# Layer 0 attention: splitting each quad's operand load over two duos and rescheduling the zero-fill stores on the sync queue

A Trainium2 kernel in raw Bass, reviewed for correctness before it was run.

## The reference

~~~python
import numpy as np
import jax
import jax.numpy as jnp
def _softmax(x, axis=-1):
    return jax.nn.softmax(x, axis=axis)
def _gelu(x):
    return jax.nn.gelu(x, approximate=True)
def _silu(x):
    return jax.nn.silu(x)
def _sigmoid(x):
    return jax.nn.sigmoid(x)
def _layernorm(x, axis=-1, eps=1e-05):
    m = jnp.mean(x, axis=axis, keepdims=True)
    v = jnp.var(x, axis=axis, keepdims=True)
    return (x - m) / jnp.sqrt(v + eps)
def _scatter_add(tgt, idx, src, axis=0):
    return tgt.at[idx].add(src)
def _segment_sum(src, seg, n):
    return jax.ops.segment_sum(src, seg, n)
kernel_name = 'mk_recurrent_d2_jaxref_r8_fc92ab'
def setup_inputs(seed: int=0):
    np.random.seed(seed)
    _w = jnp.asarray
    def _L0_attn_setup():
        import jax, jax.numpy as jnp
        import numpy as np
        B, N, D, H = (2, 256, 128, 16)
        HD = D // H
        SCALING = (D / H) ** 0.5
        EPS = 1e-05
        key = jax.random.key(seed)
        k1, k2, k3 = jax.random.split(key, 3)
        return {'z': jax.random.normal(k1, (B, N, D), dtype=jnp.float32), 'ln_scale': jnp.ones((D,), dtype=jnp.float32), 'ln_bias': jnp.zeros((D,), dtype=jnp.float32), 'w_qkv': jax.random.normal(k2, (D, 3 * D), dtype=jnp.float32) * D ** (-0.5), 'w_proj': jax.random.normal(k3, (D, D), dtype=jnp.float32) * D ** (-0.5), 'b_proj': jnp.zeros((D,), dtype=jnp.float32)}
    _L0_attn_in = _L0_attn_setup()
    def _L0_ffn_setup():
        import jax, jax.numpy as jnp
        import numpy as np
        DIM = 128
        def _reference_tuple_inner(x, W_r, W_k, W_v, mu_r, mu_k):
            B, T, C = x.shape
            x_prev = jnp.concatenate([jnp.zeros((B, 1, C), x.dtype), x[:, :-1, :]], axis=1)
            xr = mu_r * x + (1.0 - mu_r) * x_prev
            xk = mu_k * x + (1.0 - mu_k) * x_prev
            r = jax.nn.sigmoid(jnp.einsum('btc,dc->btd', xr, W_r))
            k = jnp.einsum('btc,dc->btd', xk, W_k)
            k_act = jnp.square(jax.nn.relu(k))
            out = r * jnp.einsum('btc,dc->btd', k_act, W_v)
            new_state = x[:, -1, :]
            return (out, new_state)
        key = jax.random.key(seed)
        ks = jax.random.split(key, 6)
        B, T, C = (8, 256, DIM)
        x = jax.random.normal(ks[0], (B, T, C), dtype=jnp.float32)
        s = 1.0 / np.sqrt(C)
        W_r = jax.random.uniform(ks[1], (C, C), jnp.float32, -s, s)
        W_k = jax.random.uniform(ks[2], (C, C), jnp.float32, -s, s)
        W_v = jax.random.uniform(ks[3], (C, C), jnp.float32, -s, s)
        mu_r = jax.random.uniform(ks[4], (C,), jnp.float32)
        mu_k = jax.random.uniform(ks[5], (C,), jnp.float32)
        return {'x': x, 'W_r': W_r, 'W_k': W_k, 'W_v': W_v, 'mu_r': mu_r, 'mu_k': mu_k}
    _L0_ffn_in = _L0_ffn_setup()
    def _L1_attn_setup():
        import jax, jax.numpy as jnp
        import numpy as np
        N_HEAD = 16
        N_LANDMARKS = 64
        N_ITER = 6
        def _landmarks(t, nL):
            B, nh, T, hs = t.shape
            return t.reshape(B, nh, nL, T // nL, hs).mean(axis=3)
        def _iterative_inv(K, n_iter=N_ITER):
            I = jnp.eye(K.shape[-1], dtype=K.dtype)
            denom = jnp.max(jnp.sum(K, axis=-2), axis=-1)[..., None, None]
            V = K.swapaxes(-1, -2) / denom
            for _ in range(n_iter):
                KV = K @ V
                V = 0.25 * V @ (13.0 * I - KV @ (15.0 * I - KV @ (7.0 * I - KV)))
            return V
        key = jax.random.key(seed)
        k1, k2, k3 = jax.random.split(key, 3)
        B, T, C = (4, 512, 128)
        x = jax.random.normal(k1, (B, T, C), dtype=jnp.float32)
        W_attn = jax.random.normal(k2, (C, 3 * C), dtype=jnp.float32) * (1.0 / np.sqrt(C))
        W_proj = jax.random.normal(k3, (C, C), dtype=jnp.float32) * (1.0 / np.sqrt(C))
        return {'x': x, 'W_attn': W_attn, 'W_proj': W_proj}
    _L1_attn_in = _L1_attn_setup()
    def _L1_ffn_setup():
        import jax, jax.numpy as jnp
        import numpy as np
        E = 8
        K = 2
        CAP_RATIO = 1.05
        key = jax.random.key(seed)
        ks = jax.random.split(key, 4)
        B, S, D, H = (2, 256, 128, 512)
        x = jax.random.normal(ks[0], (B, S, D), jnp.float32)
        Wg = jax.random.normal(ks[1], (E, D), jnp.float32) * 0.02
        W1 = jax.random.normal(ks[2], (E, D, H), jnp.float32) * 0.02
        b1 = jnp.zeros((E, H), jnp.float32)
        W2 = jax.random.normal(ks[3], (E, H, D), jnp.float32) * 0.02
        b2 = jnp.zeros((E, D), jnp.float32)
        return {'x': x, 'Wg': Wg, 'W1': W1, 'b1': b1, 'W2': W2, 'b2': b2}
    _L1_ffn_in = _L1_ffn_setup()
    _d = {'L0_attn_z': _L0_attn_in['z'], 'L0_attn_ln_scale': _L0_attn_in['ln_scale'], 'L0_attn_ln_bias': _L0_attn_in['ln_bias'], 'L0_attn_w_qkv': _L0_attn_in['w_qkv'], 'L0_attn_w_proj': _L0_attn_in['w_proj'], 'L0_attn_b_proj': _L0_attn_in['b_proj'], 'L0_ffn_W_r': _L0_ffn_in['W_r'], 'L0_ffn_W_k': _L0_ffn_in['W_k'], 'L0_ffn_W_v': _L0_ffn_in['W_v'], 'L0_ffn_mu_r': _L0_ffn_in['mu_r'], 'L0_ffn_mu_k': _L0_ffn_in['mu_k'], 'L1_attn_W_attn': _L1_attn_in['W_attn'], 'L1_attn_W_proj': _L1_attn_in['W_proj'], 'L1_ffn_Wg': _L1_ffn_in['Wg'], 'L1_ffn_W1': _L1_ffn_in['W1'], 'L1_ffn_b1': _L1_ffn_in['b1'], 'L1_ffn_W2': _L1_ffn_in['W2'], 'L1_ffn_b2': _L1_ffn_in['b2']}
    _x0 = _d['L0_attn_z']
    _d['L0_attn_z'] = jax.random.normal(jax.random.fold_in(jax.random.key(seed), 1), (4, 1024, 128), dtype=_x0.dtype)
    del _x0
    return _d
def reference(L0_attn_z, L0_attn_ln_scale, L0_attn_ln_bias, L0_attn_w_qkv, L0_attn_w_proj, L0_attn_b_proj, L0_ffn_W_r, L0_ffn_W_k, L0_ffn_W_v, L0_ffn_mu_r, L0_ffn_mu_k, L1_attn_W_attn, L1_attn_W_proj, L1_ffn_Wg, L1_ffn_W1, L1_ffn_b1, L1_ffn_W2, L1_ffn_b2):
    def _L0_attn_ref(z, ln_scale, ln_bias, w_qkv, w_proj, b_proj):
        import jax, jax.numpy as jnp
        import numpy as np
        B, N, D, H = (2, 256, 128, 16)
        HD = D // H
        SCALING = (D / H) ** 0.5
        EPS = 1e-05
        b, n, d = z.shape
        mu = jnp.mean(z, axis=-1, keepdims=True)
        var = jnp.mean(jnp.square(z - mu), axis=-1, keepdims=True)
        zn = (z - mu) / jnp.sqrt(var + EPS) * ln_scale + ln_bias
        qkv = zn @ w_qkv
        qkv5 = qkv.reshape(b, n, H, HD, 3)
        q = jnp.transpose(qkv5[..., 0], (0, 2, 1, 3))
        k = jnp.transpose(qkv5[..., 1], (0, 2, 1, 3))
        v = jnp.transpose(qkv5[..., 2], (0, 2, 1, 3))
        scores = jnp.einsum('bhqd,bhkd->bhqk', q, k) / SCALING
        att = jax.nn.softmax(scores, axis=-1)
        out = jnp.einsum('bhal,bhlv->bhav', att, v)
        out = jnp.transpose(out, (0, 2, 1, 3)).reshape(b, n, d)
        out = out @ w_proj + b_proj
        return z + out
    def _L0_ffn_ref(x, W_r, W_k, W_v, mu_r, mu_k):
        import jax, jax.numpy as jnp
        import numpy as np
        DIM = 128
        def _reference_tuple_inner(x, W_r, W_k, W_v, mu_r, mu_k):
            B, T, C = x.shape
            x_prev = jnp.concatenate([jnp.zeros((B, 1, C), x.dtype), x[:, :-1, :]], axis=1)
            xr = mu_r * x + (1.0 - mu_r) * x_prev
            xk = mu_k * x + (1.0 - mu_k) * x_prev
            r = jax.nn.sigmoid(jnp.einsum('btc,dc->btd', xr, W_r))
            k = jnp.einsum('btc,dc->btd', xk, W_k)
            k_act = jnp.square(jax.nn.relu(k))
            out = r * jnp.einsum('btc,dc->btd', k_act, W_v)
            new_state = x[:, -1, :]
            return (out, new_state)
        return _reference_tuple_inner(x, W_r, W_k, W_v, mu_r, mu_k)[0]
    def _L1_attn_ref(x, W_attn, W_proj):
        import jax, jax.numpy as jnp
        import numpy as np
        N_HEAD = 16
        N_LANDMARKS = 64
        N_ITER = 6
        def _landmarks(t, nL):
            B, nh, T, hs = t.shape
            return t.reshape(B, nh, nL, T // nL, hs).mean(axis=3)
        def _iterative_inv(K, n_iter=N_ITER):
            I = jnp.eye(K.shape[-1], dtype=K.dtype)
            denom = jnp.max(jnp.sum(K, axis=-2), axis=-1)[..., None, None]
            V = K.swapaxes(-1, -2) / denom
            for _ in range(n_iter):
                KV = K @ V
                V = 0.25 * V @ (13.0 * I - KV @ (15.0 * I - KV @ (7.0 * I - KV)))
            return V
        B, T, C = x.shape
        nh, nL = (N_HEAD, N_LANDMARKS)
        hs = C // nh
        qkv = x @ W_attn
        q, k, v = jnp.split(qkv, 3, axis=-1)
        def heads(t):
            return t.reshape(B, T, nh, hs).transpose(0, 2, 1, 3)
        q, k, v = (heads(q), heads(k), heads(v))
        q_l = _landmarks(q, nL)
        k_l = _landmarks(k, nL)
        L = jax.nn.softmax(jnp.einsum('bhtd,bhld->bhtl', q, k_l), axis=-1)
        P = _iterative_inv(jax.nn.softmax(jnp.einsum('bhld,bhmd->bhlm', q_l, k_l), axis=-1))
        N = jax.nn.softmax(jnp.einsum('bhld,bhtd->bhlt', q_l, k), axis=-1)
        y = L @ (P @ (N @ v))
        y = y.transpose(0, 2, 1, 3).reshape(B, T, C)
        return y @ W_proj
    def _L1_ffn_ref(x, Wg, W1, b1, W2, b2):
        import jax, jax.numpy as jnp
        import numpy as np
        E = 8
        K = 2
        CAP_RATIO = 1.05
        B, S, D = x.shape
        T = B * S
        xf = x.reshape(T, D)
        gates = jax.nn.softmax(xf @ Wg.T, axis=-1)
        topw, topi = jax.lax.top_k(gates, K)
        C = int(round(K * T * CAP_RATIO / E))
        e_ord = topi.T.reshape(-1)
        tok_ord = jnp.tile(jnp.arange(T), K)
        oh = jax.nn.one_hot(e_ord, E, dtype=jnp.int32)
        cnt = jnp.take_along_axis(jnp.cumsum(oh, 0) - oh, e_ord[:, None], 1)[:, 0]
        within = cnt < C
        pos = jnp.where(within, cnt, C)
        x_disp = xf[tok_ord]
        buf = jnp.zeros((E, C + 1, D), xf.dtype).at[e_ord, pos].add(x_disp)[:, :C]
        h = jax.nn.gelu(jnp.einsum('ecd,edh->ech', buf, W1) + b1[:, None, :], approximate=False)
        y = jnp.einsum('ech,ehd->ecd', h, W2) + b2[:, None, :]
        y_ord = y[e_ord, jnp.minimum(pos, C - 1)] * within[:, None].astype(y.dtype)
        y_tk = y_ord.reshape(K, T, D).transpose(1, 0, 2)
        cw = topw * within.reshape(K, T).T.astype(topw.dtype)
        out = jnp.einsum('tk,tkd->td', cw, y_tk)
        return out.reshape(B, S, D)
    x = L0_attn_z
    xn = _layernorm(x, axis=-1)
    s = _L0_attn_ref(xn, L0_attn_ln_scale, L0_attn_ln_bias, L0_attn_w_qkv, L0_attn_w_proj, L0_attn_b_proj)
    g = _silu(_L0_ffn_ref(xn, L0_ffn_W_r, L0_ffn_W_k, L0_ffn_W_v, L0_ffn_mu_r, L0_ffn_mu_k))
    x = x + s * g
    xn = _layernorm(x, axis=-1)
    s = _L1_attn_ref(xn, L1_attn_W_attn, L1_attn_W_proj)
    g = _silu(_L1_ffn_ref(xn, L1_ffn_Wg, L1_ffn_W1, L1_ffn_b1, L1_ffn_W2, L1_ffn_b2))
    x = x + s * g
    return x
_drawn_inputs = setup_inputs
def setup_inputs(seed=0):
    import zlib
    import numpy as np
    out = dict(_drawn_inputs(seed))
    spreads = {'L0_attn_ln_scale': (1.0, 0.6),
     'L0_attn_ln_bias': (0.0, 0.8),
     'L0_attn_b_proj': (0.0, 0.8),
     'L1_ffn_b1': (0.0, 0.8),
     'L1_ffn_b2': (0.0, 0.8)}
    factors = {'L0_attn_w_qkv': 8.0,
     'L0_attn_w_proj': 8.0,
     'L0_ffn_W_r': 6.143,
     'L0_ffn_mu_r': 8.0,
     'L1_attn_W_attn': 8.0,
     'L1_attn_W_proj': 8.0,
     'L1_ffn_Wg': 8.0,
     'L1_ffn_W1': 8.0,
     'L1_ffn_W2': 8.0}
    for name, (base, spread) in spreads.items():
        noise = np.random.default_rng([zlib.crc32(name.encode()), seed]).standard_normal(out[name].shape)
        drawn = base * np.exp(spread * noise) if base else spread * noise
        out[name] = jnp.asarray(drawn.astype(out[name].dtype))
    for name, factor in factors.items():
        out[name] = (out[name] * factor).astype(out[name].dtype)
    return out
~~~

## The kernel before

This version passed the check below.

Parts that the change does not touch are left out, as marked.

~~~python
import concourse.bass as bass
from concourse import mybir
from contextlib import ExitStack
F32 = mybir.dt.float32
BF16 = mybir.dt.bfloat16
I32 = mybir.dt.int32
ALU = mybir.AluOpType
ACT = mybir.ActivationFunctionType
AX = mybir.AxisListType
P = 128
B, T, D, H, HD = 4, 1024, 128, 16, 8
NT = B * T // P
TB = T // P
EPS = 1e-5
ATT_SCALE = float(HD) ** -0.5
NPART = 3
ROWS = NPART * NPART * HD
KROWS = 96
XROWS = ROWS + NPART
HQ = 4
QUADS = B * H // HQ
LM = 64
PAIRS = H // 2
NPAIR = B * PAIRS
E, TOPK = 8, 2
CAP = int(round(TOPK * B * T * 1.05 / E))
ENTRIES = TOPK * B * T
XT = -(-CAP // P)
LASTROWS = CAP - (XT - 1) * P
HID = 512
HC = HID // P
ROW = D + 2
BANK = 512
# ... lines 34 to 48 left out
def make(nc, ctx, ins):
# ... lines 50 to 53 left out
    g.sb = lambda name, shape, dt=F32: ctx.enter_context(nc.sbuf_tensor(name, shape, dt))
    sems = {}
    def sem(name):
        if name not in sems:
            sems[name] = nc.alloc_semaphore(name=name)
# ... lines 59 to 64 left out
    def release():
        while cleared:
            nc.release_semaphore(cleared.pop())
    g.sem, g.clear, g.release = sem, clear, release
    g.dram = lambda name, shape, dt=F32: nc.dram_tensor(name, shape, dt, kind="Internal").ap()
    g.ps = ctx.enter_context(nc.psum_tensor("psum", [P, 8 * BANK], F32))
    g.bank = lambda k, n=1: g.ps[:, k * BANK:(k + n) * BANK]
    g.X = g.sb("x_res", [P, NT, D])
    g.XNW = g.sb("x_norm", [P, NT, ROW])
    g.XN = g.XNW[:, :, 0:D]
    g.G = g.sb("gate_or_attn", [P, NT, D])
    g.ident = g.sb("ident", [P, P])
    g.wqkv0 = g.sb("wqkv0", [P, 3, P])
    g.wproj0 = g.sb("wproj0", [P, P])
    g.wr2 = [g.sb(f"wr{i}", [P, P]) for i in range(2)]
    g.wk2 = [g.sb(f"wk{i}", [P, P]) for i in range(2)]
    g.wvT = g.sb("wvT", [P, P])
    g.wqkv1 = g.sb("wqkv1", [P, 3 * P])
    g.wproj1 = g.sb("wproj1", [P, P])
    g.wgT = g.sb("wgT", [P, E])
    g.b1T = g.sb("b1T", [P, E * HC])
    g.cols = g.sb("cols", [P, 8])
    g.bproj = g.sb("bproj", [P, P])
    g.eps_pow = g.sb("eps_pow", [P, TB])
    g.mask4 = g.sb("mask4", [P, 4])
    g.headmask = g.sb("headmask", [P, H])
    g.q_ops = g.dram("q_ops", [QUADS, HQ, NPART, HD, T], BF16)
    g.k_ops = g.dram("k_ops", [QUADS, HQ, 2 * NPART - 1, HD, T], BF16)
    g.v_ops = g.dram("v_ops", [QUADS, P, HQ, TB * 2 * HD])
    g.av_out = g.dram("av_out", [QUADS, HQ, 2 * HD, T])
    g.x_disp = g.dram("x_disp", [E * CAP + ENTRIES, ROW])
    g.y_tok = g.dram("y_tok", [ENTRIES + 2 * XT * P, D])
    g.recs = g.dram("recs", [B, H, T])
    g.q1_keep = g.dram("q1_keep", [B, P, T])
    return g
def rows_times(nc, dst, lhs, rhs):
    n = rhs.shape[1]
    for t in range(TB):
        last = nc.tensor.matmul(dst[:, t * n:(t + 1) * n], lhs[:, t * P:(t + 1) * P], rhs, start=True, stop=True)
    return last
def wide(nc, dst, lhs, rhs):
    for j in range(T // BANK):
        last = nc.tensor.matmul(dst[:, j * BANK:(j + 1) * BANK], lhs, rhs[:, j * BANK:(j + 1) * BANK],
                                start=True, stop=True)
    return last
def fold(link, nc, tmp, dst, src, op):
    n = src.shape[1]
    link(nc.gpsimd.tensor_tensor(tmp[:, 0:n, 0:4], src[:, :, 0:4], src[:, :, 4:8], op))
    link(nc.gpsimd.tensor_tensor(tmp[:, 0:n, 4:6], tmp[:, 0:n, 0:2], tmp[:, 0:n, 2:4], op))
    link(nc.gpsimd.tensor_tensor(dst.unsqueeze(2), tmp[:, 0:n, 4:5], tmp[:, 0:n, 5:6], op))
ITERS = 6
COUNTS = 2
AHEAD = 12
GR = 8
NG = NPAIR // GR
SLOTS = 3
DUOS = 2 * QUADS
MROWS = 64
MAXES = 2 * TB
ITEMS = MAXES + 1
LATE = 2
T_GROUP = 5
LEAD = ITEMS + LATE - 2 * T_GROUP
EARLY = 1
RECS = B - 1
PROJECT_AT = (0, 1, 2, 3)
E_RING = 12
DISP_ROW = CAP * ROW // 5
DISP_PIECES = -(-DISP_ROW // 2048)
PIECES = DISP_PIECES + ENTRIES * D // P // 2048
LOADS0 = 16 * (4 * NPART + 1)
STORED = (48, 48, 32)
def project(g, dst, oT, which=range(TB)):
    for t in which:
        last = g.nc.tensor.matmul(dst[:, t * P:(t + 1) * P], oT[:, t * P:(t + 1) * P], g.wproj0[:, :],
                                  start=True, stop=True)
    return last
def layer0_inputs(g):
    nc, sem = g.nc, g.sem
    g.tiles0 = ExitStack()
    keep = lambda name, shape, dt=F32: g.tiles0.enter_context(nc.sbuf_tensor(name, shape, dt))
    g.q0 = [keep(f"b_q{c}", [KROWS, HQ, T], BF16) for c in range(SLOTS)]
    g.k0 = [keep(f"b_k{c}", [KROWS, HQ, T], BF16) for c in range(SLOTS)]
    g.qo = [keep(f"b_qo{c}", [P, HQ // 2, T], BF16) for c in range(SLOTS)]
    g.ko = [keep(f"b_ko{c}", [P, HQ // 2, T], BF16) for c in range(SLOTS)]
    g.v0 = [keep(f"b_v{c}", [P, HQ * P + 2 * HD]) for c in range(SLOTS)]
    part = [[keep(f"a_{c}{i}", [P, T], BF16) for i in range(NPART)] for c in "qk"]
    vs = keep("a_vs", [P, H, TB, 2 * HD])
    g.mx = keep("b_mx", [P, 2, 2, TB, 2])
    with ExitStack() as mem:
        sb = lambda name, shape, dt=F32: mem.enter_context(nc.sbuf_tensor(name, shape, dt))
        st = sb("a_stats", [P, B, TB, 6])
        mv = sb("a_mean_var", [P, B, TB, 2])
        v8 = sb("a_v8", [P, B, TB])
        rstd = sb("a_rstd", [P, B, TB])
        t8 = sb("a_t8", [P, B, TB])
        r28 = sb("a_r28", [P, B, TB])
        znb = sb("a_znb", [P, TB, D])
        xnT = sb("a_xnT", [P, T + 1])
        znT = sb("a_znT", [P, T])
        res = [sb(f"a_res{c}", [P, T]) for c in "qk"]
        rg = sb("a_rg", [P, T])
        ka = sb("a_ka", [P, T])
        kaT = sb("a_kaT", [P, T])
        pr = sb("a_pr", [P, T])
        sg = sb("a_sg", [P, T])
    raw, wrkv = pr[:, 0:3 * D], sg[:, 0:3 * D].rearrange("p (i d) -> p i d", i=3)
    wg, b1raw = sg[0:E, 3 * D:4 * D], sg[0:E * HC, 4 * D:5 * D]
    D0, D1, D2, D3 = (g.bank(2 * i, 2) for i in range(4))
    tiles = lambda ap: ap.rearrange("p (n c) -> p n c", c=P)
    with nc.Block() as block:
        @block.vector
        def _(dve):
            def stats(b):
                dve.wait_ge(sem(f"a_x{b}"), 16)
                for t in range(TB):
                    nc.vector.bn_stats(st[:, b, t, :], g.X[:, b * TB + t, :]).then_inc(sem("a_stats"), 1)
                dve.wait_ge(sem("a_stats"), (b + 1) * TB)
                for t in range(TB):
                    nc.vector.bn_aggr(mv[:, b, t, :], st[:, b, t, :]).then_inc(sem("a_moments"), 1)
                dve.wait_ge(sem("a_moments"), (b + 1) * TB)
                nc.vector.tensor_scalar(v8[:, b, :], mv[:, b, :, 1], EPS, None, ALU.add).then_inc(sem("a_var"), 1)
            def xn(b):
                dve.wait_ge(sem("a_rstd"), b + 1)
                for t in range(TB):
                    nc.vector.tensor_scalar(g.XN[:, b * TB + t, :], g.X[:, b * TB + t, :], mv[:, b, t, 0:1],
                                            rstd[:, b, t:t + 1], ALU.subtract, ALU.mult).then_inc(sem("a_xn"), 1)
            def zn(b):
                dve.wait_ge(sem("a_xn"), (b + 1) * TB)
                dve.wait_ge(sem("a_r28"), b + 1)
                if b >= 1:
                    dve.wait_ge(sem("a_zT_ps"), b)
                for t in range(TB):
# ... lines 198 to 236 left out
            for b in range(B):
# ... lines 238 to 260 left out
                nc.vector.tensor_tensor(g.G[:, b * TB:(b + 1) * TB, :], tiles(pr[:, :]), tiles(sg[:, :]), ALU.mult)\
                  .then_inc(sem("a_gate"), 1)
            for c in range(SLOTS):
                nc.vector.memset(g.v0[c][:, HQ * P:], 0.0).then_inc(sem("b_rows_set"), 1)
        @block.gpsimd
        def _(pool):
# ... lines 267 to 280 left out
            for b in range(B):
# ... lines 282 to 288 left out
                if b == 1:
                    pool.wait_ge(sem("a_r28"), 2)
                    for c in range(SLOTS):
                        nc.gpsimd.memset(g.k0[c][64:KROWS, :, :].rearrange("p h t -> p (h t)").bitcast(F32),
                                         1.0 + 0x3F80 / 2 ** 23).then_inc(sem("b_ones"), 1)
# ... lines 294 to 386 left out
                    dst = D1[:, t * P:(t + 1) * P]
                    nc.tensor.matmul(dst, now[:, t * P:(t + 1) * P], g.wr2[0][:, :], start=True, stop=False)
                    last = nc.tensor.matmul(dst, before[:, t * P:(t + 1) * P], g.wr2[1][:, :], start=False, stop=True)
                last.then_inc(sem("a_r"), 1)
                if b + 1 < B:
                    transposed_x(b + 1)
                else:
                    pe.wait_ge(sem("b_loaded0"), LOADS0)
                    pe.wait_ge(sem("a_vs"), B)
                    first_maxima(0, 1)
                pe.wait_ge(sem("a_kact"), b + 1)
                pe.wait_ge(sem("a_res"), 2 * b + 2)
                rows_times(nc, D3, kaT, g.wvT[:, :]).then_inc(sem("a_kv"), 1)
                if b + 1 < B:
                    transposed_z(b + 1)
                else:
                    pe.wait_ge(sem("a_sigr"), B)
                    first_maxima(1, FIRST)
        @block.sync
        def _(sp):
            xin = g.x_in.rearrange("b (n p) d -> p (b n) d", p=P)
            def load_x(b):
                sp.dma_start(g.X[:, b * TB:(b + 1) * TB, :], xin[:, b * TB:(b + 1) * TB, :]).then_inc(sem(f"a_x{b}"), 16)
            load_x(0)
            for i, w in enumerate((g.W_r, g.W_k, g.W_v)):
                sp.dma_start(wrkv[:, i, :], w[:, :]).then_inc(sem("w_loaded"), 16)
            sp.dma_start(wg, g.Wg[:, :]).then_inc(sem("w_loaded"), 16)
            sp.dma_start(b1raw, g.b1.rearrange("e (c p) -> (e c) p", p=P)).then_inc(sem("w_loaded"), 16)
            for i, v in enumerate((g.ln_scale, g.ln_bias, g.mu_r, g.mu_k)):
                sp.dma_start(g.cols[:, i:i + 1], v.rearrange("(p a) -> p a", a=1))\
                  .then_inc(sem("w_loaded"), 16)
            sp.dma_start(raw, g.w_qkv[:, :]).then_inc(sem("w_loaded"), 16)
            for b in range(1, B):
                load_x(b)
            sp.dma_start(g.wproj0[:, :], g.w_proj[:, :]).then_inc(sem("setup_moved"), 16)
            sp.dma_start(g.wqkv1[:, :], g.W_attn[:, :]).then_inc(sem("setup_moved"), 16)
            sp.dma_start(g.wproj1[:, :], g.W_proj[:, :]).then_inc(sem("setup_moved"), 16)
            sp.dma_start(g.bproj[:, :], g.b_proj.rearrange("(a n) -> a n", a=1).broadcast_to([P, D]))\
              .then_inc(sem("setup_moved"), 16)
            for b in range(B):
                quads = slice(b * (H // HQ), (b + 1) * (H // HQ))
                for i in range(NPART):
                    sp.wait_ge(sem(f"a_part{i + 1}"), 2 * b + 2)
                    for j, ops, slots in ((0, g.q_ops, (i,)), (1, g.k_ops, (i, i + NPART) if i + 1 < NPART else (i,))):
                        for slot in slots:
                            sp.dma_start(ops[quads, :, slot, :, :].rearrange("q h d t -> (q h) d t"), part[j][i][:, :])\
                              .then_inc(sem(f"a_stored{i}"), 16)
                    if i == 0:
                        sp.wait_ge(sem("a_vs"), b + 1)
                        sp.wait_ge(sem("a_const"), 2)
                        sp.dma_start(g.v_ops[quads, :, :, :].rearrange("q p h n -> p q h n"),
                                     vs[:, :, :, :].rearrange("p (q h) n c -> p q h (n c)", q=H // HQ))\
                          .then_inc(sem("a_v_stored"), 16)
                if b == 1:
                    wait_for_parts(g, sp, 0)
                    sp.wait_ge(sem("b_ones"), SLOTS)
                    load_quad(g, sp, 0, 0)
            sp.wait_ge(sem("setup_moved"), 16 * 4)
def wait_for_parts(g, sp, b):
    for i in range(NPART):
        sp.wait_ge(g.sem(f"a_stored{i}"), STORED[i] * (b + 1))
    sp.wait_ge(g.sem("a_v_stored"), 16 * (b + 1))
def load_quad(g, sp, quad, c):
    def moved(dst, src):
        sp.dma_start(dst, src).then_inc(g.sem(f"b_loaded{c}"), 16)
    for m in range(NPART):
        lo = NPART * HD * ((m + 2) % NPART)
        n = min(NPART * HD, MROWS - lo) // HD
        flat = "h i d t -> (i d) h t"
        moved(g.q0[c][lo:lo + NPART * HD, :, :], g.q_ops[quad, :, :, :, :].rearrange(flat))
        moved(g.k0[c][lo:lo + NPART * HD, :, :], g.k_ops[quad, :, m:m + NPART, :, :].rearrange(flat))
        odd = slice(MROWS + lo, MROWS + lo + n * HD)
        moved(g.qo[c][odd, :, :], g.q_ops[quad, 1:HQ:2, 0:n, :, :].rearrange(flat))
        moved(g.ko[c][odd, :, :], g.k_ops[quad, 1:HQ:2, m:m + n, :, :].rearrange(flat))
    moved(g.v0[c][:, 0:HQ * P], g.v_ops[quad, :, :, :].rearrange("p h n -> p (h n)"))
FIRST = 5
def maxima_scores(g, q, k, qo, ko, n, p, i):
    t, keys = slice(i // 2 * P, i // 2 * P + P), slice(i % 2 * BANK, i % 2 * BANK + BANK)
    g.nc.tensor.matmul(g.bank(2 * (n % 2)), q[0:MROWS, 2 * p, t], k[0:MROWS, 2 * p, keys], start=True, stop=True)
    return g.nc.tensor.matmul(g.bank(2 * (n % 2) + 1), qo[MROWS:P, p, t], ko[MROWS:P, p, keys], start=True, stop=True)
def max_items():
    seq = []
    for d in range(DUOS):
        for i in range(MAXES):
            if i == LATE and d:
                seq.append((d - 1, None))
            seq.append((d, i))
    return seq + [(DUOS - 1, None)]
def layer0_attention(g):
    nc, sem = g.nc, g.sem
    with ExitStack() as mem:
        sb = lambda name, shape, dt=F32: mem.enter_context(nc.sbuf_tensor(name, shape, dt))
        ex = sb("b_exp_ring", [P, E_RING, BANK])
        acc = sb("b_acc", [P, 2, BANK])
        m = sb("b_m", [P, 2, MAXES])
        neg_rest = sb("b_neg_rest", [MAXES, P])
        neg = sb("b_neg", [MAXES, NPART, P], BF16)
        zeros = sb("b_zeros", [P, 2048])
        dens = sb("d_dens", [P, RECS, P])
        num = sb("d_num", [P, T])
        den = sb("d_den", [P, T])
        oT = sb("d_oT", [P, EARLY, T])
        sm = sb("d_small", [P, 5, TB])
    t1, xc = (ap[:, :].rearrange("p (n d) -> p n d", d=D) for ap in (num, den))
    g.tiles0.close()
    q, k, v, qo, ko, mx = g.q0, g.k0, g.v0, g.qo, g.ko, g.mx
    s8, mu8, ss8, v8, rstd8 = (sm[:, i, :] for i in range(5))
    S = g.bank(0, 2)
    tiles = lambda ap: ap.rearrange("p (n c) -> p n c", c=P)
    AV = g.bank(4)
    seq = max_items()
    through = lambda kb: 2 * (kb + 1) + (kb >= T_GROUP)
    upto = lambda d, kb: min(len(seq), ITEMS * (d + 1) - 1 + LEAD + through(kb))
    with nc.Block() as block:
        @block.vector
        def _(dve):
            def item(n):
                d, i = seq[n]
                dve.wait_ge(sem("b_max_scores"), n + 1)
                if i is not None:
                    pair = g.bank(2 * (n % 2), 2).rearrange("p (h x) -> p h x", h=2)
                    nc.vector.reduce_max(mx[:, d % 2, :, i // 2, i % 2], pair, AX.X).then_inc(sem("b_max_done"), 1)
                    if i == MAXES - 1:
                        dve.wait_ge(sem("b_max_done"), n + 1)
                        nc.vector.reduce_max(m[:, d % 2, :], mx[:, d % 2, :, :, :].rearrange("p h t a -> p (h t) a"),
                                             AX.X).then_inc(sem("b_m"), 1)
                    return
                mT = g.bank(2 * (n % 2))[0:MAXES, 0:P]
                if d:
                    dve.wait_ge(sem("b_m_loaded"), 16 * NPART * d)
                nc.vector.tensor_scalar(neg[:, 0, :], mT, -1.0, None, ALU.mult).then_inc(sem("b_first"), 1)
                dve.wait_ge(sem("b_first"), d + 1)
                nc.vector.scalar_tensor_tensor(neg_rest[:, :], mT, -1.0, neg[:, 0, :], ALU.mult, ALU.subtract)\
                  .then_inc(sem("b_max_done"), 1)
            for n in range(FIRST, upto(0, -1)):
                item(n)
            for d in range(DUOS):
                for n in range(upto(d, -1), upto(d, TB - 1)):
                    item(n)
                b = d // 8 - 1
                if 0 <= b < RECS and d % 8 == 3:
                    dve.wait_ge(sem("d_dens"), 16 * (b + 1))
                    nc.vector.reciprocal(dens[:, b, :], dens[:, b, :]).then_inc(sem("d_recs"), 1)
                if 0 <= b < EARLY and d % 8 == 7:
                    dve.wait_ge(sem("d_loaded"), 32 * (b + 1))
                    nc.vector.tensor_tensor(oT[:, b, :], num[:, :], den[:, :], ALU.mult).then_inc(sem("d_oT"), 1)
# ... lines 533 to 550 left out
        def _(act):
            def evacuate(d):
                act.wait_ge(sem("b_av"), TB * (d + 1))
                if d >= 2:
                    act.wait_ge(sem(f"b_stored{d % 2}"), 16 * 4 * (d // 2))
                act.activation(acc[:, d % 2, :], AV, ACT.Copy).then_inc(sem("b_acc"), 1)
            for d in range(DUOS):
                for u in range(4 * TB):
                    n = 4 * TB * d + u
                    act.wait_ge(sem("b_scores"), n + 1)
                    if n >= E_RING:
                        act.wait_ge(sem("b_av"), (n - E_RING) // 4 + 1)
                    act.activation(ex[:, n % E_RING, :], g.bank(5 + n % 3), ACT.Exp, scale=ATT_SCALE)\
                       .then_inc(sem("b_exp_done"), 1)
                    if u == 3 and d:
                        evacuate(d - 1)
            evacuate(DUOS - 1)
        @block.tensor
        def _(pe):
            def item(n):
                d, i = seq[n]
                s, p = d // 2 % SLOTS, d % 2
                if i == 0 and p == 0 and d:
                    pe.wait_ge(sem(f"b_loaded{s}"), LOADS0 * (d // 2 // SLOTS + 1))
                if n >= 2:
                    pe.wait_ge(sem("b_max_done"), n - 1)
# ... lines 577 to 582 left out
            def times_v(group):
                d, kb = group // TB, group % TB
                s, p = d // 2 % SLOTS, d % 2
                pe.wait_ge(sem("b_exp_done"), 4 * (group + 1))
                if kb == 0 and d:
                    pe.wait_ge(sem("b_acc"), d)
                for i in range(4):
                    at_v = (2 * p + i // 2) * P + kb * 2 * HD
                    last = nc.tensor.matmul(AV[32 * i:32 * i + 32, :], v[s][:, at_v:at_v + 32],
                                            ex[:, (4 * group + i) % E_RING, :], start=(kb == 0), stop=(kb == TB - 1))
                last.then_inc(sem("b_av"), 1)
            def project_piece(piece):
                if piece == 0:
# ... lines 596 to 598 left out
                project(g, S, oT[:, 0, :], range(piece * n, (piece + 1) * n)).then_inc(sem("d_s"), 1)
            pe.wait_ge(sem("b_rows_set"), SLOTS)
            for n in range(FIRST, upto(0, -1)):
                item(n)
            for d in range(DUOS):
                s, p = d // 2 % SLOTS, d % 2
                pe.wait_ge(sem("b_m_loaded"), 16 * NPART * (d + 1))
                for kb in range(TB):
                    if d == DUOS - 1 and kb in PROJECT_AT:
                        project_piece(PROJECT_AT.index(kb))
                    for i in range(4):
                        n, h, half = 4 * (TB * d + kb) + i, 2 * p + i // 2, i % 2
                        if n >= 3:
                            pe.wait_ge(sem("b_exp_done"), n - 2)
                        nc.tensor.matmul(g.bank(5 + n % 3), k[s][0:XROWS, h, kb * P:(kb + 1) * P],
                                         q[s][0:XROWS, h, half * BANK:(half + 1) * BANK],
                                         start=True, stop=True).then_inc(sem("b_scores"), 1)
                        if i == 2 and d + kb:
                            times_v(TB * d + kb - 1)
                    for n in range(upto(d, kb - 1), upto(d, kb)):
# ... lines 619 to 621 left out
        def _(pool):
            nc.gpsimd.memset(zeros[:, :], 0.0).then_inc(sem("b_zeros"), 1)
            def parts(d):
                pool.wait_ge(sem("b_max_done"), seq.index((d, None)) + 1)
                nc.gpsimd.tensor_copy(neg[:, 1, :], neg_rest[:, :]).then_inc(sem("b_second"), 1)
                pool.wait_ge(sem("b_second"), d + 1)
# ... lines 628 to 637 left out
                  .then_inc(sem("d_recs_kept"), 16)
            def load_values(b):
                pool.wait_ge(sem("d_recs_kept"), 16 * (b + 1))
                if b < EARLY:
                    if b:
                        pool.wait_ge(sem("d_oT"), b)
                    src = g.av_out[b * 4:b * 4 + 4, :, 0:HD, :].rearrange("q h d t -> (q h) d t")
                    pool.dma_start(num[:, :], src).then_inc(sem("d_loaded"), 16)
                    src = g.recs[b:b + 1, :, :].rearrange("a h t -> (a h) t").unsqueeze(1).broadcast_to([H, HD, T])
                    pool.dma_start(den[:, :], src).then_inc(sem("d_loaded"), 16)
            def biased(b):
                xn = g.XN[:, b * TB:(b + 1) * TB, :]
                nc.gpsimd.tensor_tensor(xn, xn, g.bproj[:, :].unsqueeze(1).broadcast_to([P, TB, D]), ALU.add)\
                      .then_inc(sem("d_biased"), 1)
            for d in range(DUOS):
                parts(d)
                if 1 <= d <= B:
                    biased(d - 1)
                b = d // 8 - 1
                if 0 <= b < RECS and d % 8 == 3:
                    load_sums(b)
                if 0 <= b < RECS and d % 8 == 5:
                    store_reciprocals(b)
                if 0 <= b < RECS and d % 8 == 6:
                    load_values(b)
            for b in range(EARLY):
                pool.wait_ge(sem("d_var"), b + 1)
                nc.gpsimd.tensor_tensor(rstd8, v8, g.eps_pow[:, :], ALU.pow).then_inc(sem("d_rstd"), 1)
        @block.sync
        def _(sp):
            def store_maxima(d):
                for i in range(NPART):
                    if i == 0:
                        sp.wait_ge(sem("b_max_done"), seq.index((d, None)) + 1)
                    else:
                        sp.wait_ge(sem(("b_second", "b_third")[i - 1]), d + 1)
                    dst = q[d // 2 % SLOTS][ROWS + i:ROWS + i + 1, 2 * (d % 2):2 * (d % 2) + 2, :]
                    sp.dma_start(dst.rearrange("r h (t x) -> r (h t) x", x=P), neg[:, i, :])\
                      .then_inc(sem("b_m_loaded"), 16)
            def store_values(d):
                sp.wait_ge(sem("b_acc"), d + 1)
                for i in range(4):
                    dst = g.av_out[d // 2, 2 * (d % 2) + i // 2, :, i % 2 * BANK:(i % 2 + 1) * BANK]
                    sp.dma_start(dst, acc[32 * i:32 * i + 2 * HD, d % 2, :]).then_inc(sem(f"b_stored{d % 2}"), 16)
            disp = g.x_disp[0:E * CAP, :].rearrange("(q r) d -> q (r d)", q=E * 5)
            kept = g.y_tok[0:ENTRIES, :].rearrange("(q r) d -> q (r d)", q=P)
            def zero(piece):
                i = 2048 * piece
                if piece < DISP_PIECES:
                    n = min(2048, DISP_ROW - i)
                    sp.dma_start(disp[:, i:i + n], zeros[0:E * 5, 0:n]).then_inc(sem("disp_zeroed"), 16)
                else:
                    i -= 2048 * DISP_PIECES
                    sp.dma_start(kept[:, i:i + 2048], zeros[:, :]).then_inc(sem("disp_zeroed"), 16)
            for c in range(1, SLOTS):
                load_quad(g, sp, c, c)
            store_maxima(0)
            sp.wait_ge(sem("b_zeros"), 1)
            for d in range(DUOS):
                if d + 1 < DUOS:
                    store_maxima(d + 1)
                store_values(d)
                if d < PIECES:
                    zero(d)
                if d % 2 and d // 2 + SLOTS < QUADS:
                    sp.wait_ge(sem("b_av"), TB * (d + 1))
                    wait_for_parts(g, sp, (d // 2 + SLOTS) // 4)
                    load_quad(g, sp, d // 2 + SLOTS, d // 2 % SLOTS)
            for s in range(2):
                sp.wait_ge(sem(f"b_stored{s}"), 16 * 4 * QUADS)
            sp.wait_ge(sem("disp_zeroed"), 16 * PIECES)
def heads_of(ap, mask, n):
    return ap.unsqueeze(1).broadcast_to([P, H, n]), over_last(mask, n)
COUPLES = ((0, 2), (1, 3), (4, 6), (5, 7))
NC = len(COUPLES)
VL = D + E
def layer0_outputs(g):
    nc, sem = g.nc, g.sem
    g.LG = g.sb("logits", [P, NT, E])
    g.KS = g.sb("k_softmax", [P, NPAIR, LM])
    g.NV = g.sb("nv", [P, NPAIR, HD])
    g.KL = g.sb("kl_sums", [P, B, LM])
    g.CW = g.sb("choice_weight", [P, TOPK, NT])
    g.gates = g.sb("r_gates", [P, NT, E])
    g.gx = g.sb("r_gx", [P, NT, E])
    g.oh = g.sb("r_onehot", [P, TOPK, NT, E])
    g.rsum = g.sb("r_sum", [P, NT])
    g.fold = g.sb("r_fold", [P, TOPK * NT, 6])
    g.idx = g.sb("r_idx", [P, TOPK, NT])
    g.upper = g.sb("r_upper", [P, P])
    g.ones = g.sb("r_ones", [P, P])
    g.iint = g.sb("r_iota_int", [P, E + TOPK * NT], I32)
    g.iof = g.sb("r_iota", [P, E + TOPK * NT])
    with ExitStack() as mem:
        sb = lambda name, shape, dt=F32: mem.enter_context(nc.sbuf_tensor(name, shape, dt))
        dens = sb("c_dens", [P, P])
        num = sb("c_num", [P, T])
        den = sb("c_den", [P, T])
        oT = sb("c_oT", [P, T])
        sm = sb("c_small", [P, 8, TB])
        t1 = sb("c_t1", [P, TB, D])
        xc = sb("c_xc", [P, TB, D])
        xT = sb("c_xT", [P, T])
        xsum = sb("c_xsum", [P, LM])
        qT = sb("c_qT", [P, T])
        kT = sb("c_kT", [P, T])
        vl = sb("c_vl", [P, TB, VL])
        wvl = sb("c_wvl", [P, VL])
        kl = sb("c_kl", [P, LM])
        qlm = sb("c_qlm", [P, HQ, LM])
        kx = sb("c_kx", [P, HQ, 2, LM])
        ke = sb("c_ke", [P, PAIRS, LM])
        en = sb("c_en", [P, 2, T])
        enT = sb("c_enT", [P, TB, H * LM])
        nvT = sb("c_nvT", [P, 4, LM])
        nm = sb("c_nm", [P, PAIRS])
        nden = sb("c_nden", [P, PAIRS])
        nrec = sb("c_nrec", [P, PAIRS])
    D0, D3, D1, D2 = (g.bank(2 * i, 2) for i in range(4))
    s8, mu8, ss8, v8, rstd8, kmx, ksum, krec = (sm[:, i, :] for i in range(8))
    tiles = lambda ap: ap.rearrange("p (n c) -> p n c", c=P)
    QSUM, KSUM = D0[:, 0:LM], D0[:, LM:2 * LM]
    KPS = g.bank(4, 4).rearrange("p (j x) -> p j x", j=4)[:, :, 0:2 * LM].rearrange("p j (r n) -> p j r n", r=2)
    NVPS = D0[:, 0:4 * LM].rearrange("p (i n) -> p i n", i=4)
    NVT = lambda r: D0[:, BANK + r * P:BANK + (r + 1) * P]
    vl_at = lambda t: slice((1 + t // 3) * BANK + t % 3 * VL, (1 + t // 3) * BANK + (t % 3 + 1) * VL)
    strip = lambda p: slice(32 * (p // 2), 32 * (p // 2) + 32)
    landmarks = lambda p: qlm[strip(p), 2 * (p % 2):2 * (p % 2) + 2, :].rearrange("p h n -> p (h n)")
    place = lambda p: next(2 * c + pair.index(p) for c, pair in enumerate(COUPLES) if p in pair)
    mine = lambda n: slice(n * TB, (n + 1) * TB)
    with nc.Block() as block:
        @block.vector
        def _(dve):
# ... lines 771 to 828 left out
            def batch(b):
# ... lines 830 to 840 left out
                for c in range(NC):
# ... lines 842 to 847 left out
                    else:
                        for part in ((0,), (1, 2), (3, 4), (5,))[c]:
                            router(part)
                    if b == 0 and c == 0:
                        dve.wait_ge(sem("c_dens"), 16)
                        nc.vector.reciprocal(dens[:, :], dens[:, :]).then_inc(sem("c_recs"), 1)
# ... lines 854 to 909 left out
        def _(act):
            def batch(b):
# ... lines 912 to 932 left out
                for c in range(NC):
# ... lines 934 to 942 left out
                    transposed_out(c, 0)
                    if c == 0 and b == B - 1:
                        act.wait_ge(sem("r_gx"), 1)
                        act.activation(g.gates[:, :, :], g.gx[:, :, :], ACT.Exp).then_inc(sem("r_exp"), 1)
# ... lines 947 to 955 left out
        def _(pe):
# ... lines 957 to 964 left out
            def batch(b):
# ... lines 966 to 996 left out
                def transposed(c, s):
# ... lines 998 to 1003 left out
                    if c == 0:
                        pe.wait_ge(sem("c_v"), 2 * (b + 1))
                        if s and b + 1 < B:
                            pe.wait_ge(sem("c_t1"), b + 2 - EARLY)
                    for t in range(TB):
# ... lines 1009 to 1073 left out
STEPS = 4
TURNS = NT // STEPS
SPAN = STEPS * P
# ... lines 1077 to 1086 left out
def inverse_and_routing(g):
# ... lines 1088 to 1095 left out
    ZW = LM + HD
    with ExitStack() as mem:
        sb = lambda name, shape, dt=F32: mem.enter_context(nc.sbuf_tensor(name, shape, dt))
        AZ = sb("i_az", [P, NPAIR, ZW])
        X = sb("i_x", [P, NPAIR, LM])
# ... lines 1101 to 1106 left out
    PR = 3 * NG
# ... lines 1108 to 1286 left out
def layer1_attention(g):
# ... lines 1288 to 1292 left out
    with ExitStack() as mem:
        sb = lambda name, shape, dt=F32: mem.enter_context(nc.sbuf_tensor(name, shape, dt))
# ... lines 1295 to 1301 left out
    SC = g.bank(0, 4).rearrange("p (i c) -> p i c", c=BANK)[:, :, 0:HQ * LM].rearrange("p i (h n) -> p i h n", n=LM)
    qs, klm, sums, spread = g.qs, g.klm, g.sums, g.spread
    LT = g.bank(4, 2)
    NUM, DEN, WIDE, OUT = ([g.bank(k)] * (TURNS - 1) + [g.bank(e)] for k, e in ((6, 1), (7, 0), (7, 2), (7, 3)))
    NUM_AT, DEN_AT, SPREAD_AT, OUT_AT = 2, 3, 4, 5
    with nc.Block() as block:
# ... lines 1308 to 1328 left out
        def _(dve):
# ... lines 1330 to 1337 left out
            for n in range(NT):
# ... lines 1339 to 1343 left out
                for half in range(2):
                    i = slice(2 * half, 2 * half + 2)
                    nc.vector.tensor_tensor(lx[:, n % 2, i, :, :], SC[:, i, :, :],
                                            mh[:, n % 2, i, :].unsqueeze(3).broadcast_to([P, 2, HQ, LM]), ALU.subtract)\
                      .then_inc(sem("f_lx"), 1)
                if n >= STEPS + DEN_AT and n % STEPS == DEN_AT % STEPS:
                    reciprocals(n // STEPS - 1)
                if n >= STEPS + SPREAD_AT and n % STEPS == SPREAD_AT % STEPS:
                    divided(n // STEPS - 2)
            reciprocals(TURNS - 1)
# ... lines 1354 to 1356 left out
        def _(act):
            def transposed_out(n):
                k, s = n // STEPS, n % STEPS
                act.wait_ge(sem("f_lT_ps"), n + 1)
                if k >= 2 and s == 0:
                    act.wait_ge(sem("f_den"), k - 1)
                act.activation(lT[:, k % 2, :, s * P:(s + 1) * P], LT.rearrange("p (n c) -> p n c", c=P), ACT.Copy)\
# ... lines 1364 to 1373 left out
            for n in range(NT):
                if n >= STEPS + SPREAD_AT and n % STEPS == SPREAD_AT % STEPS:
                    spread_out(n // STEPS - 2)
                act.wait_ge(sem("f_lx"), 2 * (n + 1))
# ... lines 1378 to 1381 left out
                if n >= 1:
                    transposed_out(n - 1)
                if n >= STEPS + OUT_AT and n % STEPS == OUT_AT % STEPS:
                    kept(n // STEPS - 2)
            transposed_out(NT - 1)
# ... lines 1387 to 1390 left out
        def _(pe):
            def scores(n):
                k, s, b = n // STEPS, n % STEPS, n // TB
                pe.wait_ge(sem(f"f_q{k % 2}"), 16 * (k // 2 + 1))
                for i in range(4):
                    if n >= 1 and i % 2 == 0:
                        pe.wait_ge(sem("f_lx"), 2 * n - 1 + i // 2)
                    rows = slice(32 * i, 32 * i + 32)
# ... lines 1399 to 1417 left out
            def denominators(k, which=range(STEPS)):
                if 1 <= k < TURNS - 1:
                    pe.wait_ge(sem("f_out"), k)
                for s in which:
                    pe.wait_ge(sem("f_lT"), STEPS * k + s + 1)
                    for r in range(2):
                        for j in range(4):
                            last = nc.tensor.matmul(DEN[k][32 * j:32 * j + 32, 0:P], sums[:, s, r, :],
                                                    lT[:, k % 2, 2 * j + r, s * P:(s + 1) * P],
                                                    start=(s == 0 and r == 0), stop=(s == STEPS - 1 and r == 1))
                    if s == STEPS - 1:
                        last.then_inc(sem("f_den"), 1)
# ... lines 1430 to 1444 left out
            for n in range(NT):
                scores(n)
                for stage, turn in stages:
                    k, s = (n - turn) // STEPS - 1, (n - turn) % STEPS
                    if s == 0 and k >= 0:
                        stage(k)
                if n >= 1:
# ... lines 1452 to 1461 left out
CHUNKS = [(i * CAP // 3, (i + 1) * CAP // 3) for i in range(3)]
GROUPS = ((0, 4), (4, 8), (8, XT))
LAST_GROUPS = ((0, 3), (3, 6), (6, XT))
LAST_CHUNKS = [(lo * P, min(hi * P, CAP)) for lo, hi in LAST_GROUPS]
def experts(g):
    nc, sem = g.nc, g.sem
    with ExitStack() as mem:
        sb = lambda name, shape, dt=F32: mem.enter_context(nc.sbuf_tensor(name, shape, dt))
# ... lines 1470 to 1479 left out
    SENT = 16 * XT
    NCH = len(CHUNKS)
    XLOADS, WLOADS = 16 * 2, 16 * 3
    LAST = E // 2 - 1
    ex = lambda j, per, c, n: j * (2 * per) + (c * per + n)
    rows = lambda t: P if t < XT - 1 else LASTROWS
    final = lambda j, c: j == LAST and c == 1
    def hidden_part(j, c, n):
        if final(j, c):
# ... lines 1489 to 1642 left out
PARTS = 2 * B
def combine(g):
    nc, sem = g.nc, g.sem
    with ExitStack() as mem:
        sb = lambda name, shape, dt=F32: mem.enter_context(nc.sbuf_tensor(name, shape, dt))
# ... lines 1648 to 1699 left out
_INS = ['L0_attn_z', 'L0_attn_ln_scale', 'L0_attn_ln_bias', 'L0_attn_w_qkv', 'L0_attn_w_proj', 'L0_attn_b_proj',
        'L0_ffn_W_r', 'L0_ffn_W_k', 'L0_ffn_W_v', 'L0_ffn_mu_r', 'L0_ffn_mu_k', 'L1_attn_W_attn', 'L1_attn_W_proj',
        'L1_ffn_Wg', 'L1_ffn_W1', 'L1_ffn_b1', 'L1_ffn_W2', 'L1_ffn_b2']
_OUTS = [((B, T, D), 'float32')]
def kernel(**inputs):
# ... lines 1705 to 1710 left out
    for name in _INS:
        a = _np.ascontiguousarray(inputs[name])
        arrays[f"in_{name}_dram"] = a
        args.append(nc.dram_tensor(f"in_{name}_dram", a.shape, _mybir.dt.from_np(a.dtype), kind="ExternalInput").ap())
    for i, (shape, dtype) in enumerate(_OUTS):
        dt = _mybir.dt.from_np(_np.dtype(dtype))
        args.append(nc.dram_tensor(f"out_{i}_dram", shape, dt, kind="ExternalOutput").ap())
# ... lines 1718 to 1722 left out
~~~

## The change

The sync queue in layer 0 attention loads the next quad's q, k and v operands and also zero-fills the dispatch and token buffers in DRAM. The change cuts each quad load into two parts, issued at consecutive duos, so that the queue carries smaller bursts between the urgent maxima and value stores. The zero-fill pieces move to a schedule, `ZERO_AT`. It puts the dispatch pieces on even duos beside the lighter half load and the token pieces at the end, when quad loads run out.

~~~diff
--- before.py
+++ after.py
@@ -131,8 +131,10 @@
 E_RING = 12
 DISP_ROW = CAP * ROW // 5
 DISP_PIECES = -(-DISP_ROW // 2048)
 PIECES = DISP_PIECES + ENTRIES * D // P // 2048
+SOONER, LATER = range(2), range(2, NPART + 1)
+ZERO_AT = [2 * i for i in range(DISP_PIECES)] + [2 * (QUADS - SLOTS) + i for i in range(PIECES - DISP_PIECES)]
 LOADS0 = 16 * (4 * NPART + 1)
 STORED = (48, 48, 32)
 def project(g, dst, oT, which=range(TB)):
     for t in which:
@@ -445,21 +447,23 @@
 def wait_for_parts(g, sp, b):
     for i in range(NPART):
         sp.wait_ge(g.sem(f"a_stored{i}"), STORED[i] * (b + 1))
     sp.wait_ge(g.sem("a_v_stored"), 16 * (b + 1))
-def load_quad(g, sp, quad, c):
+def load_quad(g, sp, quad, c, parts=range(NPART + 1)):
     def moved(dst, src):
         sp.dma_start(dst, src).then_inc(g.sem(f"b_loaded{c}"), 16)
-    for m in range(NPART):
+    for m in parts:
+        if m == NPART:
+            moved(g.v0[c][:, 0:HQ * P], g.v_ops[quad, :, :, :].rearrange("p h n -> p (h n)"))
+            continue
         lo = NPART * HD * ((m + 2) % NPART)
         n = min(NPART * HD, MROWS - lo) // HD
         flat = "h i d t -> (i d) h t"
         moved(g.q0[c][lo:lo + NPART * HD, :, :], g.q_ops[quad, :, :, :, :].rearrange(flat))
         moved(g.k0[c][lo:lo + NPART * HD, :, :], g.k_ops[quad, :, m:m + NPART, :, :].rearrange(flat))
         odd = slice(MROWS + lo, MROWS + lo + n * HD)
         moved(g.qo[c][odd, :, :], g.q_ops[quad, 1:HQ:2, 0:n, :, :].rearrange(flat))
         moved(g.ko[c][odd, :, :], g.k_ops[quad, 1:HQ:2, m:m + n, :, :].rearrange(flat))
-    moved(g.v0[c][:, 0:HQ * P], g.v_ops[quad, :, :, :].rearrange("p h n -> p (h n)"))
 FIRST = 5
 def maxima_scores(g, q, k, qo, ko, n, p, i):
     t, keys = slice(i // 2 * P, i // 2 * P + P), slice(i % 2 * BANK, i % 2 * BANK + BANK)
     g.nc.tensor.matmul(g.bank(2 * (n % 2)), q[0:MROWS, 2 * p, t], k[0:MROWS, 2 * p, keys], start=True, stop=True)
@@ -696,14 +700,16 @@
             for d in range(DUOS):
                 if d + 1 < DUOS:
                     store_maxima(d + 1)
                 store_values(d)
-                if d < PIECES:
-                    zero(d)
-                if d % 2 and d // 2 + SLOTS < QUADS:
-                    sp.wait_ge(sem("b_av"), TB * (d + 1))
-                    wait_for_parts(g, sp, (d // 2 + SLOTS) // 4)
-                    load_quad(g, sp, d // 2 + SLOTS, d // 2 % SLOTS)
+                if d in ZERO_AT:
+                    zero(ZERO_AT.index(d))
+                new = (d - 1) // 2 + SLOTS
+                if d and new < QUADS:
+                    if d % 2:
+                        sp.wait_ge(sem("b_av"), TB * (d + 1))
+                        wait_for_parts(g, sp, new // 4)
+                    load_quad(g, sp, new, new % SLOTS, (LATER, SOONER)[d % 2])
             for s in range(2):
                 sp.wait_ge(sem(f"b_stored{s}"), 16 * 4 * QUADS)
             sp.wait_ge(sem("disp_zeroed"), 16 * PIECES)
 def heads_of(ap, mask, n):
~~~

## The check

The check is the build for the chip, then a run in the instruction-level simulator with its race detector on. The run must end, and the outputs must be finite and agree with the reference within bounds. The ways it can end:

A. it passes
B. a data race: two accesses to the same memory (SBUF, PSUM or DRAM) that nothing orders, a PSUM bank conflict among them
C. a semaphore race: a wait that different increments can meet, or an increment or clear that is not ordered with a wait and can change what the wait sees
D. deadlock or hang: instructions wait on each other for ever, whether the build finds the cycle, the simulator stops, or the run times out
E. NaN or inf turns up in an output or on the way
F. wrong values: finite, but they differ from the reference by more than the check allows
G. a read of memory that was never written or still holds another tile's data, or an access out of bounds
H. the build refuses the kernel: no space, an operand or instruction that the hardware rules do not allow, or a check of the builder such as low-precision accumulation
I. the chip stops the program with an error

## The review, before the run

**Split load, contents.** `LOADER` parts are `SOONER` = 0, 1 and `LATER` = 2, 3. Parts 0 to 2 issue four DMAs each, and part 3 issues the v load. That is 13 DMAs, matching `LOADS0 = 16 * (4 * NPART + 1)`. The call for quad 0 in `layer0_inputs` and the calls for quads 1 and 2 use the default, which is all four parts.

**Split load, indices.** `new = (d - 1) // 2 + SLOTS` gives 3 at d=1 and d=2, 4 at d=3 and d=4, and so on to 15 at d=25 and d=26. Every quad from 3 to 15 gets both halves once, and `new % SLOTS` is the slot used before. d=0 is excluded by `if d`.

**Slot reuse.** The odd trip waits `b_av >= TB * (d + 1)`, after which both duos of the old quad are finished on PE. The `LATER` half follows on the same in-order queue, so it inherits that wait and `wait_for_parts`. The loads write rows 0 to 71 of `q0`. The maxima rows start at `ROWS` = 72 and are untouched. Safe.

**Can the later half arrive too late and lock?** Quad 3 is first needed by the maxima item of duo 6, seq index 101.
- `upto(4, kb)` is 93 + `through(kb)`, so PE reaches that item at d=4, kb=4.
- The `LATER` half is issued at trip 2, after `b_acc >= 3`, which ScalarE reaches early in duo 3.
- `store_maxima(4)` at trip 3 needs index 86, and PE has passed 92 by the end of duo 3.

There is no cycle here.

**Semaphore `b_loaded{c}`.** Each wait is for the full total. The next load of that slot starts only after the old quad has been consumed. Safe.

**Zero-fill schedule, with numbers.** This is the place that deserves the least trust.
- `CAP` = round(1075.2) = 1075.
- `DISP_ROW` = 1075 * 130 // 5 = 27950.
- `DISP_PIECES` = ceil(27950 / 2048) = 14.
- The token pieces number 8192 * 128 // 128 // 2048 = 4, so `PIECES` = 18.

The first list, `2 * i for i in range(14)`, is 0, 2, ..., 26. The second starts at `2 * (QUADS - SLOTS)` = 26 and gives 26, 27, 28, 29. The value 26 therefore occurs twice, at positions 13 and 14.

The loop runs `if d in ZERO_AT: zero(ZERO_AT.index(d))`. One trip issues one piece, and `index` returns the first position. At d=26 it issues piece 13. At d=27, 28 and 29 it issues pieces 15, 16 and 17. Piece 14, the first 2048 columns of `kept`, is never issued.

Seventeen DMAs each add 16 to `disp_zeroed`, which ends at 272. The block closes with `sp.wait_ge(sem("disp_zeroed"), 16 * PIECES)`, which wants 288. No other increment of that semaphore is shown. The earlier version issued exactly 18 at d = 0 to 17 and met the wait exactly, so a hidden spare increment is unlikely. SP waits for ever at the end of `layer0_attention`, and the kernel cannot leave that block.

**What would come after.** The unwritten part of `y_tok` could give NaN or an uninitialised read in the combine stage, but that stage lies beyond the hang. A data race among zero pieces is not present: the pieces cover disjoint columns and `zeros` is written once, before `b_zeros`.

**Shapes and build.** The operands and SBUF use are unchanged, and the last dispatch piece is still 1326 columns wide. Numerics are untouched.

Chances: A 2%, B 1%, C 1%, D 93%, E 0.5%, F 0.5%, G 1.5%, H 0.5%, I 0%.

Forecast: D.

## The result

The version deadlocked.

~~~text
DeadlockException: Deadlock detected!
simulate(): machine quiescent with 5 timeline(s) still parked — deadlock:
  core 0 I-11139: parked on SemWait { wait: SyncWait { sync_type: semaphore, id: 175, ant_name: Some("disp_zeroed"), wait_mode: sem_ge_imm, wait_value: Some(288), wait_reg: None }, receive_overhead_ns: 0 }
  core 0 I-11141: parked on SemWait { wait: SyncWait { sync_type: semaphore, id: 97, ant_name: Some("barrier_Pool_Activation_PE_DVE_SP_release"), wait_mode: sem_ge_imm, wait_value: Some(1), wait_reg: None }, receive_overhead_ns: 4 }
  core 0 I-11143: parked on SemWait { wait: SyncWait { sync_type: semaphore, id: 97, ant_name: Some("barrier_Pool_Activation_PE_DVE_SP_release"), wait_mode: sem_ge_imm, wait_value: Some(1), wait_reg: None }, receive_overhead_ns: 12 }
  core 0 I-11145: parked on SemWait { wait: SyncWait { sync_type: semaphore, id: 97, ant_name: Some("barrier_Pool_Activation_PE_DVE_SP_release"), wait_mode: sem_ge_imm, wait_value: Some(1), wait_reg: None }, receive_overhead_ns: 11 }
  core 0 I-11149: parked on SemWait { wait: SyncWait { sync_type: semaphore, id: 96, ant_name: Some("barrier_Pool_Activation_PE_DVE_SP_gather"), wait_mode: sem_ge_imm, wait_value: Some(4), wait_reg: None }, receive_overhead_ns: 8 }
  Core 0: SP is stuck at I-11139 (UnconditionalBranch, just after kernel.py:685): disp_zeroed (Sem175) is 272 and must be >= 288. Everything found on this core that adds to it has run; SP I-11115 (DMACopy, kernel.py:695) is the last in program order.
  Core 0: DVE is stuck at I-11145 (EventSemaphore, just before kernel.py:883): barrier_Pool_Activation_PE_DVE_SP_release (Sem97) is 0 and must be >= 1. PL I-11150 (EventSemaphore, just before kernel.py:63) would add 4, but comes 1 instruction after I-11149, where PL is stuck; 5 more instructions would add to it.
  Core 0: ACT is stuck at I-11141 (EventSemaphore, just before kernel.py:919): barrier_Pool_Activation_PE_DVE_SP_release (Sem97) is 0 and must be >= 1. PL I-11150 (EventSemaphore, just before kernel.py:63) would add 4, but comes 1 instruction after I-11149, where PL is stuck; 5 more instructions would add to it.
  Core 0: PL is stuck at I-11149 (EventSemaphore, just before kernel.py:63): barrier_Pool_Activation_PE_DVE_SP_gather (Sem96) is 3 and must be >= 4. SP I-11146 (Drain, just before kernel.py:1061) would add 1, but comes 1 instruction after I-11139, where SP is stuck; 20 more instructions would add to it.
[cut]
~~~

## The repair

A later version passed the same check. Against the failing version:

~~~diff
--- before.py
+++ after.py
@@ -127,19 +127,19 @@
 LEAD = ITEMS + LATE - 2 * T_GROUP
 EARLY = 1
 RECS = B - 1
 PROJECT_AT = (0, 1, 2, 3)
 E_RING = 12
 DISP_ROW = CAP * ROW // 5
 DISP_PIECES = -(-DISP_ROW // 2048)
 PIECES = DISP_PIECES + ENTRIES * D // P // 2048
 SOONER, LATER = range(2), range(2, NPART + 1)
-ZERO_AT = [2 * i for i in range(DISP_PIECES)] + [2 * (QUADS - SLOTS) + i for i in range(PIECES - DISP_PIECES)]
+ZERO_AT = [2 * i for i in range(DISP_PIECES)] + [2 * (QUADS - SLOTS) + 1 + i for i in range(PIECES - DISP_PIECES)]
 LOADS0 = 16 * (4 * NPART + 1)
 STORED = (48, 48, 32)
 def project(g, dst, oT, which=range(TB)):
     for t in which:
         last = g.nc.tensor.matmul(dst[:, t * P:(t + 1) * P], oT[:, t * P:(t + 1) * P], g.wproj0[:, :],
                                   start=True, stop=True)
     return last
 def layer0_inputs(g):
     nc, sem = g.nc, g.sem
~~~

## Why

**The fault.** Two lines disagree about how many zero-fill pieces the sync queue stores. The schedule is

`ZERO_AT = [2 * i for i in range(DISP_PIECES)] + [2 * (QUADS - SLOTS) + i for i in range(PIECES - DISP_PIECES)]`

and it is read by `if d in ZERO_AT:` followed by `zero(ZERO_AT.index(d))`.

**The numbers.** `CAP` is 1075, so `DISP_ROW` is 1075 * 130 // 5 = 27950 and `DISP_PIECES` is 14. The token buffer adds 8192 * 128 / 128 / 2048 = 4 pieces, so `PIECES` is 18. With `QUADS` = 16 and `SLOTS` = 3:

- the first part of the list is 0, 2, ..., 26;
- the second part is 26, 27, 28, 29.

The value 26 stands at positions 13 and 14. Each trip of the loop issues at most one piece, and `index` returns the first position. Trip 26 therefore issues piece 13, and trips 27, 28 and 29 issue pieces 15, 16 and 17. Piece 14, the first 2048 columns of `kept`, has no trip.

**How the message comes about.** Seventeen stores add 16 each, which is 272. The tool reports `disp_zeroed (Sem175) is 272 and must be >= 288`, and 288 is `16 * PIECES`. It adds `Everything found on this core that adds to it has run`, so no increment is merely late.

**Waiter and holder.** In code order, the waiter is SP at `sp.wait_ge(sem("disp_zeroed"), 16 * PIECES)`, after the loop over `DUOS`. No holder stands behind it, because the eighteenth increment was never emitted. SP's Drain comes one instruction after that wait and would add the fourth count to the barrier's gather semaphore. Pool waits there with 3 of 4. DVE and ACT wait on the release, which Pool would give one instruction after its own wait. The I-11143 timeline waits on the same release; its engine's line is cut off. These four are consequences, and there is no cycle among them.

The previous version used `if d < PIECES: zero(d)`, which names each of 18 pieces once.

**The repair.** One line changes: the second part starts at `2 * (QUADS - SLOTS) + 1`, giving 27, 28, 29, 30. All 18 entries are then distinct, and the largest is below `DUOS` = 32. Trip 26 issues piece 13, and trips 27 to 30 issue pieces 14 to 17. The count reaches 288.

This is a cure. The wait keeps its value, and the missing part of `y_tok` is now written. Lowering the wait to 272 would only have let the kernel go on without that zero fill (not run).

**What has nothing to do with it.** The `parts` argument of `load_quad`, `SOONER`, `LATER` and the new `new` arithmetic are unchanged in the version that passed.

**Not settled.** No run shows what a kernel that got past the wait without piece 14 would have produced. The code that reads `y_tok` is left out.

## On a chip

By the code it would hang on a chip too: the eighteenth increment is not in the program, so SP never passes its wait and the other engines stay at the block's barrier. The Trainium skill's page on debugging hangs lists unsatisfiable semaphore waits among the usual causes of a hang; no chip run is shown.

## The review in hindsight

The review was right. The deciding step was to expand both parts of `ZERO_AT` into numbers and notice that 26 occurs twice. It then followed `ZERO_AT.index(d)` to see that piece 14 is lost rather than issued second. From there, 17 * 16 = 272 against 288 gave the exact values that the tool printed.

It also addressed a gap that the left-out lines leave open. It argued from the earlier version, which met the same wait with exactly 18 increments, that a hidden spare increment was unlikely. What settles it is the tool's value of 272, exactly 17 stores, with its remark that everything found on this core that adds to the semaphore has run.

Its account of the split load, including the slot reuse and the lead of the maxima items, agrees with the later version, which passed with those lines unchanged. One small slip: it writes of `LOADER` parts, a name that does not occur in the code; the two names are `SOONER` and `LATER`.

## What to carry to other kernels

When a change replaces a plain count by a table of trips, write the table out with real numbers and check that every entry is distinct and inside the loop's range. A lookup by value with `index` drops the second of two equal entries without any complaint. Then count the increments that are really emitted against the final wait: a wait computed from the intended number of pieces hangs when one piece is skipped. If such a wait falls short, restore the missing piece, because the wait guards data that some later stage may read.
